# A change to a kernel

A Trainium2 kernel in raw Bass. Each change is traced through the code before it is run; then its result is given, and at the end why.

## The inputs

From the reference program:

~~~python
kernel_name = 'mk_macaron_d1_jaxref_r4_000b4e'
~~~

The reference program's inputs, by name, type and shape:

~~~text
L0_attn_x: float32 [4, 1024, 512]
L0_attn_wq: float32 [512, 512]
L0_attn_wk: float32 [512, 512]
L0_attn_wv: float32 [512, 512]
L0_attn_wo: float32 [512, 512]
L0_attn_inv_freq: float32 [16]
L0_ffn_W1: float32 [2048, 512]
L0_ffn_W2: float32 [512, 2048]
L0_ffn_W3: float32 [2048, 512]
~~~

## The kernel

This version passes the check below. Parts that the changes do not touch are left out, as marked.

~~~python
from contextlib import ExitStack
import numpy as np
import concourse.bass as bass
from concourse import mybir
FP32 = mybir.dt.float32
FP32R = mybir.dt.float32r
ALU = mybir.AluOpType
ACT = mybir.ActivationFunctionType
AX = mybir.AxisListType
B, S, D, HID = 4, 1024, 512, 2048
HEADS = 16
HD = D // HEADS
NF = HD // 2
P = 128
TOK = 512
TILES = B * S // TOK
SUBS = TOK // P
KT = D // P
HT = HID // P
POS = S // P
EPS = 1e-5
# ... lines 22 to 28 stand in the diff
    def mark(self, ins):
        ins.then_inc(self.sem, 1)
        self.k += 1
        return self.start + self.k
def wide(ap, dim, n):
    shape = list(ap.shape)
    shape[dim] = n
    return ap.broadcast_to(shape)
def build(nc, x, up_raw, w2t, attn_raw, inv_freq, hadamard, identity, out):
    ctx = ExitStack()
    with ctx:
        def sb(name, shape, dt=FP32):
            return ctx.enter_context(nc.sbuf_tensor(name, shape, dt))
        def sem(name):
            return ctx.enter_context(nc.semaphore(name))
        up_pairs = nc.dram_tensor("up_pairs", [HT, P, 2 * 2 * KT * P], FP32).ap()
        down_pairs = nc.dram_tensor("down_pairs", [HT, P, 2 * D], FP32).ap()
        w_attn = sb("w_attn", [P, 4, 2, KT, D], FP32R)
        w_up = sb("w_up", [P, 2, 2, 2, KT, P], FP32R)
        w_down = sb("w_down", [P, 2, 2, D], FP32R)
        xt = [sb(f"xt{i}", [P, 2, KT, TOK], FP32R) for i in range(2)]
        hid = sb("hid", [P, 2, 2, TOK], FP32R)
        gated = sb("gated", [P, 2, TOK])
        x_in = sb("x_in", [P, SUBS, D])
        x_mid = sb("x_mid", [P, SUBS, D])
        x_out = sb("x_out", [P, SUBS, D])
        tok = sb("tok", [P, 4 * SUBS, D])
        prod = sb("prod", [P, 2, 2 * HEADS * HD])
        scores = sb("scores", [P, HEADS, HEADS])
        head_max = sb("head_max", [P, HEADS])
        head_sum = sb("head_sum", [P, HEADS])
        cos_t = sb("cos_t", [P, TILES * SUBS, NF])
        sin_t = sb("sin_t", [P, TILES * SUBS, NF])
        ident = sb("ident", [P, P])
        hada = sb("hada", [P, P])
# ... lines 64 to 67 left out
        eps = sb("eps", [P, SUBS])
        mixed = sb("mixed", [P, HEADS, HD])
        carrier = sb("carrier", [P, 64])
# ... lines 71 to 90 stand in the diff
        s_up_hi = sem("s_up_hi")
        s_up_lo = sem("s_up_lo")
        s_wattn = sem("s_wattn")
        s_up_done = sem("s_up_done")
        s_silu = sem("s_silu")
        s_h = sem("s_h")
        s_hid_hi = sem("s_hid_hi")
        s_hid_lo = sem("s_hid_lo")
        s_down_done = sem("s_down_done")
        s_added = sem("s_added")
# ... lines 101 to 103 left out
        s_ln = sem("s_ln")
        s_xt_ps = sem("s_xt_ps")
        s_xt_hi = sem("s_xt_hi")
        s_xt_lo = sem("s_xt_lo")
        s_wo = sem("s_wo")
        s_x2 = sem("s_x2")
        s_mid = sem("s_mid")
# ... lines 111 to 113 left out
        s_v = sem("s_v")
        s_shift = sem("s_shift")
        s_exp = sem("s_exp")
        s_attn = sem("s_attn")
        s_dve = sem("s_dve")
# ... lines 119 to 124 stand in the diff
        def _(sp):
            def up_slot(u):
                return w_up[:, u].rearrange("p a b c d -> p (a b c d)").bitcast(FP32)
            def down_slot(u):
# ... lines 129 to 160 stand in the diff
                sp.wait_ge(s_up_lo, j + 1)
                sp.dma_start(up_pairs[j], up_slot(u)).then_inc(s_up_stored[u], 16)
            for u in range(2):
                sp.wait_ge(s_up_stored[u], 8 * HT)
            def load_up(j, u):
                sp.dma_start(up_slot(u), slab(up_pairs, j)).then_inc(s_up_loaded[u], 16)
            def load_down(j, u):
                sp.dma_start(down_slot(u), slab(down_pairs, j)).then_inc(s_down_loaded[u], 16)
            def weights(b):
                with sp.Fori(0, HT // 2) as jj:
                    for u in range(2):
                        sp.wait_ge(s_up_done, HT * b + 2 * jj + u - 1)
# ... lines 173 to 221 stand in the diff
                            pe.wait_ge(s_up_hi, j + 1)
                            pe.wait_ge(s_up_lo, j + 1)
                        else:
                            pe.wait_ge(s_up_loaded[u], 16 * (HT // 2 * (b - 1) + jj + 1))
# ... lines 226 to 257 stand in the diff
                                   w_attn[:, m, 0, k, :], w_attn[:, m, 1, k, :], k == 0, k == KT - 1)
                return ins
            def qkv(i, X, ln, build, first):
                pe.wait_ge(s_xt_lo, 4 * (build + 1))
                for s in range(SUBS):
                    if s < 2:
                        if not first:
                            pe.wait_ge(s_x2, SUBS * (i - 1) + 2 * s + 2)
                    else:
                        pe.wait_ge(s_rope, SUBS * i + s - 1)
                    for m in (Q, K):
                        ins = project(m, gu[:, 2 * (s % 2) + m, :], X, s)
                    ins.then_inc(s_qk, 1)
                    if s == 1 and not first:
                        pe.wait_ge(s_ln, ln + 1)
                        transposes(lambda t: 12 + t, acc, range(KT))
# ... lines 274 to 286 stand in the diff
                    ins = nc.tensor.transpose(gu[:, k, s * P:(s + 1) * P], x_mid[:, s, k * P:(k + 1) * P], ident[:])
                ins.then_inc(s_xt_ps, 1)
            pe.wait_ge(s_xt_lo, 4)
            ffn(0, xt[0], False, first_block=True)
            pe.wait_ge(s_ln, 2)
            transposes(lambda s: 12 + s, acc, range(KT))
            pe.wait_ge(s_wattn, 4)
            qkv(0, xt[0], None, 1, True)
# ... lines 295 to 303 stand in the diff
                pe.wait_ge(s_xt_lo, 4 * e)
                ffn(2 * i - 1, xt[0], True, lambda: pe.wait_ge(s_attn, SUBS * i), lambda s: 2 * s)
                wo(i, e)
                pe.wait_ge(s_ln, l + 1)
                transposes(lambda s: 12 + s, acc, range(KT))
                qkv(i, xt[0], l + 1, e + 1, False)
                pe.wait_ge(s_xt_lo, 4 * (e + 3))
                pe.wait_ge(s_v, SUBS * (i + 1))
                ffn(2 * i, xt[1], not last, lambda: pe.wait_ge(s_ln, l + 3), lambda s: 12 + s)
            with pe.Fori(1, LAST) as i:
# ... lines 314 to 374 stand in the diff
                if wait:
                    act.wait_ge(s_up_done, n - 1)
                    act.wait_ge(s_up_stored[u], 16 * jj)
                nc.scalar.activation(w_up[:, u, 0].rearrange("p a b c -> p (a b c)"), prod[:, u, :], ACT.Copy).then_inc(s_up_hi, 1)
            up_high(0, 0, 0, False)
# ... lines 380 to 427 stand in the diff
            nc.gpsimd.memset(eps[:], EPS).then_inc(s_tabs, 1)
            nc.gpsimd.iota(scores[:].rearrange("p a b -> p (a b)")[:, 0:POS], pattern=[[P, POS]], base=0,
                           channel_multiplier=1, allow_small_or_imprecise_dtypes=True).then_inc(s_tabs, 1)
            pool.wait_ge(s_tabs, 3)
            def inverse_root(l):
                pool.wait_ge(s_var, l + 1)
                nc.gpsimd.tensor_tensor(rstd[:], mean_var[:, :, 1], eps[:], ALU.add).then_inc(s_eps, 1)
# ... lines 435 to 447 stand in the diff
            chain = Count(s_dve)
            def link(ins):
                dve.wait_ge(s_dve, chain.mark(ins))
            places = iter(range(1, 64))
            def small_copy():
                at = next(places)
                return nc.vector.tensor_copy(carrier[:, at:at + 1], carrier[:, 0:1])
# ... lines 455 to 493 stand in the diff
                if isinstance(slot, int):
                    return heads(tok[:, slot, :])
                return tok[:, bass.ds(slot, 1), :].rearrange("p o (h d) -> p (o h) d", h=HEADS)
            def qk_piece(s, g, half):
# ... lines 498 to 501 left out
            def pv_piece(s, g, half):
# ... lines 503 to 507 left out
            def qk_sum(g, half):
                return nc.vector.tensor_reduce(scores[:, 2 * g:2 * g + 2, :],
                                               prod[:, half, :].rearrange("p (h t d) -> p h t d", h=2, t=HEADS), AX.X, ALU.add)
            def pv_sum(s, g, half):
                return nc.vector.tensor_reduce(mixed[:, 2 * g:2 * g + 2, :],
                                               prod[:, half, :].rearrange("p (h d t) -> p h d t", h=2, d=HD), AX.X, ALU.add)
# ... lines 514 to 518 left out
            def row_sums(c):
                dve.wait_ge(s_exp, c + 1)
                dve.wait_ge(s_attn, c)
                link(nc.vector.tensor_reduce(head_sum[:], scores[:], AX.X, ALU.add))
# ... lines 523 to 567 stand in the diff
                x1, x2 = src[:, :, :, 0], src[:, :, :, 1]
                dst = tok[:, 2 * s:2 * s + 2, :].rearrange("p m (h e f) -> p (m h) e f", h=HEADS, e=2)
# ... lines 570 to 577 left out
                dve.wait_ge(s_dve, chain.start + chain.k)
                at = []
                for r, part, a, t in ((0, 0, x1, cos_t), (0, 1, x2, sin_t), (1, 0, x1, sin_t), (1, 1, x2, cos_t)):
                    ins = nc.vector.tensor_tensor(tmp(r, part), a, table(t), ALU.mult)
                    at.append(chain.mark(ins))
                dve.wait_ge(s_dve, at[1])
                nc.vector.tensor_tensor(dst[:, :, 0, :], tmp(0, 0), tmp(0, 1), ALU.subtract)
# ... lines 585 to 598 stand in the diff
            C1 = 6.28125
            C2 = float(np.float32(np.round((TWO_PI - C1) * 2.0 ** 21) / 2.0 ** 21))
            C3 = float(np.float32(TWO_PI - C1 - C2))
            LIMIT = float(np.float32(3.1415925))
            for table, quarter in ((sin_t, 0.0), (cos_t, 0.25)):
# ... lines 604 to 609 left out
                link(nc.vector.scalar_tensor_tensor(r, turns, -C3, r, ALU.mult, ALU.add))
                if quarter:
# ... lines 612 to 644 stand in the diff
            dve.wait_ge(s_trig, 2 * B)
            for s in range(SUBS):
                rope(0, s)
# ... lines 648 to 668 stand in the diff
                dve.wait_ge(s_freq_out, 16 * i)
                after_attention(i, l + 1)
                rope(i, 0)
                rope(i, 1)
                xt_low(xt[1], acc, e + 2)
                rope(i, 2)
                rope(i, 3)
                if not last:
                    dve.wait_ge(s_x, 16 * (i + 2))
                    layer_norm(x_in, normed, l + 2)
                carry(s_v, SUBS * (i + 1))
# ... lines 680 to 702 stand in the diff
        h = np.block([[h, h], [h, -h]]).astype(np.float32)
    return h
# ... lines 705 to 726 left out
~~~

## The check

Each version is built for the chip and then run in the instruction-level simulator with its race detector on. The run must end, and the outputs must be finite and agree with the reference within bounds. A version can fail by a data race, a semaphore race, a deadlock, NaN or inf, wrong values, a read of memory that it has not written, or a refusal by the build. The simulator fills memory that was never written with NaN and refuses most reads of bytes that still belong to an earlier tile. The race detector takes semaphore waits and drains, with what follows from them, as order. Queue order serves between TensorE's matmuls and transposes, except in the row-tile case below; on another engine it does not order a compute instruction's write after an earlier compute instruction's read, whatever the distance. It also counts as data races, when nothing orders them, two engines on one PSUM bank and 32-partition quadrant, reads included; two matmuls from different row tiles of one tiling mode into one bank and quadrant; and two Pool instructions in which different Q7 cores both read or both write the same 16 partitions, the cores being counted from each operand's start partition. A wait on an engine's compute instruction covers its earlier compute instructions. Most reads of SBUF or PSUM bytes last written under another tensor's name are refused, padding included.

## Change 1, to the kernel above

~~~diff
--- before.py
+++ after.py
@@ -22,7 +22,8 @@
 DOWN_SCALE = 0.5 / float(np.sqrt(HID))
 SCORE_SCALE = 1.0 / float(np.sqrt(HD))
 Q, K, V, O = range(4)
-ADDS_TILE = 4
+W2_CUTS = 4
+CUT = D // W2_CUTS
 class Count:
     def __init__(self, sem):
         self.sem, self.start, self.k = sem, 0, 0
@@ -71,20 +72,22 @@
         minus_half = sb("minus_half", [P, SUBS])
         acc = ctx.enter_context(nc.psum_tensor("acc", [P, SUBS, TOK], FP32))
         gu = ctx.enter_context(nc.psum_tensor("gu", [P, 4, TOK], FP32))
-        s_const = sem("s_const")
-        s_w2 = sem("s_w2")
+        s_ident = sem("s_ident")
+        s_hada = sem("s_hada")
+        s_w2 = [sem(f"s_w2_{c}") for c in range(W2_CUTS)]
         s_x = sem("s_x")
         s_attn_raw = [sem(f"s_attn_raw{m}") for m in range(4)]
         s_up_raw = [sem(f"s_up_raw{i}") for i in range(2)]
         s_up_loaded = [sem(f"s_up_loaded{i}") for i in range(2)]
         s_down_loaded = [sem(f"s_down_loaded{i}") for i in range(2)]
         s_up_stored = [sem(f"s_up_stored{i}") for i in range(2)]
-        s_down_stored = [sem(f"s_down_stored{i}") for i in range(2)]
+        s_down_stored = [sem(f"s_down_stored{i}") for i in range(KT)]
         s_freq_out = sem("s_freq_out")
         s_tabs = sem("s_tabs")
         s_trig = sem("s_trig")
         s_angle = sem("s_angle")
         s_fwht = sem("s_fwht")
+        s_fwht_pool = sem("s_fwht_pool")
         s_had_ps = sem("s_had_ps")
         s_down_hi = sem("s_down_hi")
         s_down_lo = sem("s_down_lo")
@@ -119,6 +122,12 @@
         s_pool = sem("s_pool")
         block = ctx.enter_context(nc.Block())
         LAST = TILES - 1
+        HALVES = (range(0, 2), range(2, 4))
+        ALL = range(SUBS)
+        def columns(subs):
+            return slice(subs[0] * P, (subs[-1] + 1) * P)
+        EVEN = ((3, 3, 2), (1, 3, 2, 2, 0))
+        DENSE = ((4, 4), (4, 4))
         x_v = x.rearrange("(i s p) d -> i p s d", p=P, s=SUBS)
         out_v = out.rearrange("(i s p) d -> i p s d", p=P, s=SUBS)
         @block.sync
@@ -129,32 +138,35 @@
                 return w_down[:, u].rearrange("p a n -> p (a n)").bitcast(FP32)
             def slab(pairs, j):
                 return pairs[bass.ds(j, 1)].rearrange("o p n -> p (o n)")
-            sp.dma_start(tok[:], w2t.rearrange("a p n -> p a n")).then_inc(s_w2, 16)
-            sp.dma_start(hada[:], hadamard).then_inc(s_const, 16)
-            sp.dma_start(ident[:], identity).then_inc(s_const, 16)
+            sp.dma_start(x_in[:], x_v[0]).then_inc(s_x, 16)
+            sp.dma_start(ident[:], identity).then_inc(s_ident, 16)
+            for c in (W2_CUTS - 1, *range(W2_CUTS - 1)):
+                sp.dma_start(tok[:, :, c * CUT:(c + 1) * CUT],
+                             w2t[:, :, c * CUT:(c + 1) * CUT].rearrange("a p n -> p a n")).then_inc(s_w2[c], 16)
+                if c == 0:
+                    for j in range(2):
+                        sp.dma_start(prod[:, j, :], up_raw[j]).then_inc(s_up_raw[j], 16)
+            sp.dma_start(hada[:], hadamard).then_inc(s_hada, 16)
             sp.dma_start(freq[:], wide(inv_freq.rearrange("(a f) -> a f", a=1), 0, P)).then_inc(s_freq_out, 16)
-            sp.dma_start(x_in[:], x_v[0]).then_inc(s_x, 16)
-            for j in range(2):
-                sp.dma_start(prod[:, j, :], up_raw[j]).then_inc(s_up_raw[j], 16)
             for a in range(HT):
                 sp.wait_ge(s_down_hi, a + 1)
                 sp.wait_ge(s_down_lo, a + 1)
-                sp.dma_start(down_pairs[a], down_slot(a % 2)).then_inc(s_down_stored[a % 2], 16)
-            for u in range(2):
-                sp.wait_ge(s_down_stored[u], 8 * HT)
+                sp.dma_start(down_pairs[a].rearrange("p (a n) -> p a n", a=2), xt[1][:, :, a % KT, :].bitcast(FP32))\
+                  .then_inc(s_down_stored[a % KT], 16)
+                if a == 1:
+                    for u in range(2):
+                        sp.wait_ge(s_down_stored[u], 16)
+                        sp.dma_start(down_slot(u), down_pairs[u]).then_inc(s_down_loaded[u], 16)
+            for u in range(KT):
+                sp.wait_ge(s_down_stored[u], 16 * HT // KT)
             for m in range(4):
                 sp.dma_start(tok[:, 4 * m:4 * m + 4, :], attn_raw[m]).then_inc(s_attn_raw[m], 16)
-            for j in range(2):
-                sp.dma_start(down_slot(j), down_pairs[j]).then_inc(s_down_loaded[j], 16)
             with sp.Fori(0, HT // 2 - 1) as jj:
                 for u in range(2):
                     sp.wait_ge(s_up_hi, 2 * jj + u + 1)
                     sp.wait_ge(s_up_lo, 2 * jj + u + 1)
                     sp.dma_start(slab(up_pairs, 2 * jj + u), up_slot(u)).then_inc(s_up_stored[u], 16)
-                    sp.dma_start(prod[:, u, :],
-                                 slab(up_raw, 2 * jj + u + 2)).then_inc(s_up_raw[u], 16)
-                    sp.wait_ge(s_down_done, 2 * jj + u + 1)
-                    sp.dma_start(down_slot(u), slab(down_pairs, 2 * jj + u + 2)).then_inc(s_down_loaded[u], 16)
+                    sp.dma_start(prod[:, u, :], slab(up_raw, 2 * jj + u + 2)).then_inc(s_up_raw[u], 16)
             for u in range(2):
                 j = HT - 2 + u
                 sp.wait_ge(s_up_hi, j + 1)
@@ -173,49 +185,35 @@
                         load_up(2 * jj + u, u)
                         sp.wait_ge(s_down_done, HT * b + 2 * jj + u - 1)
                         load_down(2 * jj + u, u)
-            sp.wait_ge(s_mid, 1)
-            sp.dma_start(x_in[:], x_v[1]).then_inc(s_x, 16)
-            def iteration(i, last):
-                weights(2 * i - 1)
-                if not last:
-                    sp.wait_ge(s_mid, i + 1)
-                    sp.dma_start(x_in[:].rearrange("p s d -> p s d"),
-                                 x_v[bass.ds(i + 1, 1)].rearrange("o p s d -> p (o s) d")).then_inc(s_x, 16)
-                weights(2 * i)
-                sp.wait_ge(s_added, SUBS * (2 * i + 1))
-                sp.dma_start(out_v[bass.ds(i - 1, 1)].rearrange("o p s d -> p (o s) d"), x_out[:]).then_inc(s_freq_out, 16)
-            with sp.Fori(1, LAST) as i:
-                iteration(i, False)
-            iteration(LAST, True)
-            weights(2 * TILES - 1)
-            sp.wait_ge(s_added, SUBS * 2 * TILES)
-            sp.dma_start(out_v[LAST], x_out[:]).then_inc(s_freq_out, 16)
-            sp.wait_ge(s_freq_out, 16 * (TILES + 1))
+            with sp.Fori(1, 2 * TILES + 1) as b:
+                weights(b)
         @block.tensor
         def _(pe):
             def products(o, w_hi, w_lo, m_hi, m_lo, first, last):
                 nc.tensor.matmul(o, w_hi, m_hi, start=first, stop=False)
                 nc.tensor.matmul(o, w_hi, m_lo, start=False, stop=False)
                 return nc.tensor.matmul(o, w_lo, m_hi, start=False, stop=last)
-            def up(n, u, X):
+            def up(n, u, X, cols):
                 for w in range(2):
                     for k in range(KT):
-                        ins = products(gu[:, 2 * u + w, :], w_up[:, u, 0, w, k, :], w_up[:, u, 1, w, k, :],
-                                       X[:, 0, k, :], X[:, 1, k, :], k == 0, k == KT - 1)
+                        ins = products(gu[:, 2 * u + w, cols], w_up[:, u, 0, w, k, :], w_up[:, u, 1, w, k, :],
+                                       X[:, 0, k, cols], X[:, 1, k, cols], k == 0, k == KT - 1)
                 ins.then_inc(s_up_done, 1)
-            def down(n, u, first, last):
+            def down(n, u, subs, first, last):
                 pe.wait_ge(s_hid_lo, n + 1)
-                for s in range(SUBS):
+                for s in subs:
                     ins = products(acc[:, s, :], hid[:, u, 0, s * P:(s + 1) * P], hid[:, u, 1, s * P:(s + 1) * P],
                                    w_down[:, u, 0, :], w_down[:, u, 1, :], first, last)
                 ins.then_inc(s_down_done, 1)
-            def transposes(src, bank, ks):
+            def transposes(src, bank, ks, subs=range(SUBS)):
                 for k in ks:
-                    for s in range(SUBS):
+                    for s in subs:
                         ins = nc.tensor.transpose(bank[:, k, s * P:(s + 1) * P], tok[:, src(s), k * P:(k + 1) * P], ident[:])
                     ins.then_inc(s_xt_ps, 1)
-            def ffn(b, X, build, before_build=None, src=None, first_block=False):
+            def ffn(b, X, build, before_build=None, src=None, first_block=False, subs=range(SUBS), build_subs=range(SUBS),
+                    added=None):
                 n0 = HT * b
+                cols = slice(subs[0] * P, (subs[-1] + 1) * P)
                 def slabs(j, jj, u, kind):
                     if kind == "up":
                         if first_block:
@@ -226,32 +224,33 @@
                     else:
                         pe.wait_ge(s_down_loaded[u], 16 * (HT // 2 * b + jj + 1))
                 slabs(0, 0, 0, "up")
-                up(n0, 0, X)
+                up(n0, 0, X, cols)
                 slabs(1, 0, 1, "up")
-                up(n0 + 1, 1, X)
+                up(n0 + 1, 1, X, cols)
                 if not first_block:
-                    pe.wait_ge(s_added, SUBS * b)
+                    pe.wait_ge(s_added, SUBS * b if added is None else added)
                 else:
+                    hadamard_products()
                     pe.wait_ge(s_down_lo, HT)
                     pe.wait_ge(s_down_hi, HT)
                 slabs(0, 0, 0, "down")
-                down(n0, 0, True, False)
+                down(n0, 0, subs, True, False)
                 with pe.Fori(1, HT // 2) as jj:
                     for u in range(2):
                         slabs(2 * jj + u, jj, u, "up")
                         pe.wait_ge(s_h, n0 + 2 * jj + u - 1)
-                        up(n0 + 2 * jj + u, u, X)
+                        up(n0 + 2 * jj + u, u, X, cols)
                         v = 1 - u
                         slabs(2 * jj + u - 1, jj - v, v, "down")
-                        down(n0 + 2 * jj + u - 1, v, False, False)
+                        down(n0 + 2 * jj + u - 1, v, subs, False, False)
                 if build:
                     before_build()
                     pe.wait_ge(s_h, n0 + HT - 1)
-                    transposes(src, gu, (0, 1))
+                    transposes(src, gu, (0, 1), build_subs)
                     pe.wait_ge(s_h, n0 + HT)
-                    transposes(src, gu, (2, 3))
+                    transposes(src, gu, (2, 3), build_subs)
                 slabs(HT - 1, HT // 2 - 1, 1, "down")
-                down(n0 + HT - 1, 1, False, True)
+                down(n0 + HT - 1, 1, subs, False, True)
             def project(m, o, X, s):
                 for k in range(KT):
                     ins = products(o, X[:, 0, k, s * P:(s + 1) * P], X[:, 1, k, s * P:(s + 1) * P],
@@ -274,13 +273,16 @@
                 for s in range(SUBS):
                     pe.wait_ge(s_rope, SUBS * i + s // 2 + 3)
                     project(V, gu[:, s, :], X, s).then_inc(s_v_ps, 1)
-            pe.wait_ge(s_const, 32)
-            pe.wait_ge(s_fwht, 1)
-            for a in range(HT):
-                if a >= 4:
-                    pe.wait_ge(s_down_hi, a - 3)
-                    pe.wait_ge(s_down_lo, a - 3)
-                nc.tensor.matmul(acc[:, a % 4, :], hada[:], tok[:, a, :], start=True, stop=True).then_inc(s_had_ps, 1)
+            def hadamard_products():
+                pe.wait_ge(s_hada, 16)
+                pe.wait_ge(s_fwht, 1)
+                pe.wait_ge(s_fwht_pool, 1)
+                for a in range(HT):
+                    if a >= 4:
+                        pe.wait_ge(s_down_hi, a - 3)
+                        pe.wait_ge(s_down_lo, a - 3)
+                    nc.tensor.matmul(acc[:, a % 4, :], hada[:], tok[:, a, :], start=True, stop=True).then_inc(s_had_ps, 1)
+            pe.wait_ge(s_ident, 16)
             pe.wait_ge(s_ln, 1)
             for k in range(KT):
                 for s in range(SUBS):
@@ -295,9 +297,9 @@
             pe.wait_ge(s_ln, 3)
             pe.wait_ge(s_v, SUBS)
             transposes(lambda s: 12 + s, gu, range(KT))
-            def wo(i, build):
+            def wo(i, build, subs=range(SUBS)):
                 pe.wait_ge(s_xt_lo, 4 * (build + 1))
-                for s in range(SUBS):
+                for s in subs:
                     project(O, gu[:, s, :], xt[1], s).then_inc(s_wo, 1)
             def iteration(i, last):
                 e, l = 3 + 4 * (i - 1), 3 + 3 * (i - 1)
@@ -314,61 +316,52 @@
                 iteration(i, False)
             iteration(LAST, True)
             e, l = 3 + 4 * LAST - 1, 3 + 3 * LAST - 1
-            pe.wait_ge(s_attn, SUBS * TILES)
+            pe.wait_ge(s_attn, SUBS * LAST + 2)
             pe.wait_ge(s_h, HT * (2 * TILES - 1))
-            transposes(lambda s: 2 * s, gu, range(KT))
-            wo(TILES, e)
-            pe.wait_ge(s_ln, l + 1)
-            pe.wait_ge(s_added, SUBS * (2 * TILES - 1))
-            transposes(lambda s: 12 + s, acc, range(KT))
-            pe.wait_ge(s_xt_lo, 4 * (e + 2))
-            pe.wait_ge(s_x2, SUBS * TILES)
-            ffn(2 * TILES - 1, xt[1], False)
+            transposes(lambda s: 2 * s, gu, range(KT), HALVES[0])
+            for half, subs in enumerate(HALVES):
+                wo(TILES, e + 2 * half, subs)
+                pe.wait_ge(s_ln, l + half + 1)
+                pe.wait_ge(s_added, SUBS * (2 * TILES - 1) + 2 * half)
+                transposes(lambda s: 12 + s, acc, range(KT), subs)
+                pe.wait_ge(s_xt_lo, 4 * (e + 2 * half + 2))
+                pe.wait_ge(s_x2, SUBS * LAST + 2 * (half + 1))
+                ffn(2 * TILES - 1 + half, xt[0], half == 0, lambda: pe.wait_ge(s_attn, SUBS * TILES), lambda s: 2 * s,
+                    subs=subs, build_subs=HALVES[1], added=SUBS * (2 * TILES - 1) + 2 * half)
         @block.scalar
         def _(act):
-            def silu(n, u, wait):
+            def silu(n, u, wait, cols=columns(ALL)):
                 act.wait_ge(s_up_done, n + 1)
                 if wait:
                     act.wait_ge(s_hid_lo, n - 1)
-                nc.scalar.activation(gated[:, u, :], gu[:, 2 * u, :], ACT.Silu).then_inc(s_silu, 1)
-            def hid_high(n, u, wait):
+                nc.scalar.activation(gated[:, u, cols], gu[:, 2 * u, cols], ACT.Silu).then_inc(s_silu, 1)
+            def hid_high(n, u, wait, cols=columns(ALL)):
                 act.wait_ge(s_h, n + 1)
                 if wait:
                     act.wait_ge(s_down_done, n - 1)
-                nc.scalar.activation(hid[:, u, 0, :], gated[:, u, :], ACT.Copy).then_inc(s_hid_hi, 1)
-            def xt_high(X, bank, build):
+                nc.scalar.activation(hid[:, u, 0, cols], gated[:, u, cols], ACT.Copy).then_inc(s_hid_hi, 1)
+            def xt_high(X, bank, build, cols=columns(ALL)):
                 for k in range(KT):
                     act.wait_ge(s_xt_ps, 4 * build + k + 1)
-                    nc.scalar.activation(X[:, 0, k, :], bank[:, k, :], ACT.Copy).then_inc(s_xt_hi, 1)
-            def ffn(b, attention):
-                n0 = HT * b
+                    nc.scalar.activation(X[:, 0, k, cols], bank[:, k, cols], ACT.Copy).then_inc(s_xt_hi, 1)
+            def ffn(b, attention, plan=EVEN, subs=ALL):
+                n0, cols = HT * b, columns(subs)
                 if attention is None:
                     with act.Fori(0, HT // 2) as jj:
                         for u in range(2):
-                            silu(n0 + 2 * jj + u, u, True)
-                            hid_high(n0 + 2 * jj + u, u, True)
+                            silu(n0 + 2 * jj + u, u, True, cols)
+                            hid_high(n0 + 2 * jj + u, u, True, cols)
                 else:
-                    with act.Fori(0, 2) as h:
-                        for j in range(HT // 2):
-                            silu(n0 + 8 * h + j, j % 2, True)
-                            hid_high(n0 + 8 * h + j, j % 2, True)
-                            if j == HT // 4:
+                    steps = len(plan[0]) + len(plan[1])
+                    with act.Fori(0, HT // steps) as h:
+                        for j in range(steps):
+                            silu(n0 + steps * h + j, j % 2, True, cols)
+                            hid_high(n0 + steps * h + j, j % 2, True, cols)
+                            if j == len(plan[0]):
                                 exp(attention + h)
             def exp(c):
                 act.wait_ge(s_shift, c + 1)
                 nc.scalar.activation(scores[:], scores[:], ACT.Exp, scale=SCORE_SCALE).then_inc(s_exp, 1)
-            act.wait_ge(s_angle, 1)
-            nc.scalar.activation(sin_t[:, 0:POS], sin_t[:, 0:POS], ACT.Sin).then_inc(s_trig, 1)
-            nc.scalar.activation(cos_t[:, 0:POS], cos_t[:, 0:POS], ACT.Sin).then_inc(s_trig, 1)
-            act.wait_ge(s_trig, 2)
-            for r in range(1, B):
-                nc.scalar.activation(sin_t[:, r * POS:(r + 1) * POS], sin_t[:, 0:POS], ACT.Copy).then_inc(s_trig, 1)
-                nc.scalar.activation(cos_t[:, r * POS:(r + 1) * POS], cos_t[:, 0:POS], ACT.Copy).then_inc(s_trig, 1)
-            for a in range(HT):
-                act.wait_ge(s_had_ps, a + 1)
-                if a >= 2:
-                    act.wait_ge(s_down_stored[a % 2], 16 * (a // 2))
-                nc.scalar.activation(w_down[:, a % 2, 0, :], acc[:, a % 4, :], ACT.Copy, scale=DOWN_SCALE).then_inc(s_down_hi, 1)
             xt_high(xt[0], gu, 0)
             def up_high(n, jj, u, wait):
                 act.wait_ge(s_up_raw[u], 16 * (jj + 1))
@@ -380,48 +373,83 @@
             up_high(1, 0, 1, False)
             for u in range(2):
                 silu(u, u, False)
+            for a in range(HT):
+                act.wait_ge(s_had_ps, a + 1)
+                if a >= KT:
+                    act.wait_ge(s_down_stored[a % KT], 16 * (a // KT))
+                nc.scalar.activation(xt[1][:, 0, a % KT, :], acc[:, a % 4, :], ACT.Copy, scale=DOWN_SCALE).then_inc(s_down_hi, 1)
+            for u in range(2):
                 hid_high(u, u, False)
+            act.wait_ge(s_angle, 1)
+            nc.scalar.activation(sin_t[:, 0:POS], sin_t[:, 0:POS], ACT.Sin).then_inc(s_trig, 1)
+            nc.scalar.activation(cos_t[:, 0:POS], cos_t[:, 0:POS], ACT.Sin).then_inc(s_trig, 1)
+            act.wait_ge(s_trig, 2)
+            for r in range(1, B):
+                nc.scalar.activation(sin_t[:, r * POS:(r + 1) * POS], sin_t[:, 0:POS], ACT.Copy).then_inc(s_trig, 1)
+                nc.scalar.activation(cos_t[:, r * POS:(r + 1) * POS], cos_t[:, 0:POS], ACT.Copy).then_inc(s_trig, 1)
+            for u in range(KT):
+                act.wait_ge(s_down_stored[u], 16 * HT // KT)
             with act.Fori(1, HT // 2) as jj:
                 for u in range(2):
                     up_high(2 * jj + u, jj, u, True)
                     silu(2 * jj + u, u, True)
                     hid_high(2 * jj + u, u, True)
+                    act.dma_start(w_down[:, u].rearrange("p a n -> p (a n)").bitcast(FP32),
+                                  down_pairs[bass.ds(2 * jj + u, 1)].rearrange("o p n -> p (o n)")).then_inc(s_down_loaded[u], 16)
             def move_x(i):
                 act.wait_ge(s_added, SUBS * (2 * i) if not isinstance(i, int) or i > 0 else SUBS)
                 act.wait_ge(s_ln, 3 + 3 * (i - 1) + 1 if not isinstance(i, int) or i > 0 else 2)
                 if not isinstance(i, int) or i > 0:
                     act.wait_ge(s_x2, SUBS * i)
                 nc.scalar.activation(x_mid[:], x_in[:], ACT.Copy).then_inc(s_mid, 1)
+            def load_x(i):
+                act.wait_ge(s_mid, i)
+                act.dma_start(x_in[:], x_v[i] if isinstance(i, int) else
+                              x_v[bass.ds(i, 1)].rearrange("o p s d -> p (o s) d")).then_inc(s_x, 16)
+            def store_out(i):
+                act.wait_ge(s_added, SUBS * (2 * i + 3))
+                act.dma_start(out_v[i] if isinstance(i, int) else
+                              out_v[bass.ds(i, 1)].rearrange("o p s d -> p (o s) d"), x_out[:]).then_inc(s_freq_out, 16)
             def values(i):
                 for s in range(SUBS):
                     act.wait_ge(s_v_ps, SUBS * i + s + 1)
                     nc.scalar.activation(tok[:, 8 + s, :], gu[:, s, :], ACT.Copy).then_inc(s_v, 1)
             xt_high(xt[0], acc, 1)
             move_x(0)
+            load_x(1)
             values(0)
             xt_high(xt[0], gu, 2)
-            for c in range(2):
-                exp(c)
-            def iteration(i, last):
+            def iteration(i, first, last):
                 e = 3 + 4 * (i - 1)
-                ffn(2 * i - 1, SUBS * (i - 1) + 2)
+                if first:
+                    ffn(1, 0, DENSE)
+                else:
+                    ffn(2 * i - 1, SUBS * (i - 1) + 2)
                 xt_high(xt[1], gu, e)
                 xt_high(xt[0], acc, e + 1)
                 move_x(i)
+                if not last:
+                    load_x(i + 1)
                 xt_high(xt[1], acc, e + 2)
                 values(i)
                 ffn(2 * i, SUBS * i)
                 if not last:
                     xt_high(xt[0], gu, e + 3)
-            with act.Fori(1, LAST) as i:
-                iteration(i, False)
-            iteration(LAST, True)
-            for c in (SUBS * TILES - 2, SUBS * TILES - 1):
-                exp(c)
+                store_out(i - 1)
+            iteration(1, True, False)
+            with act.Fori(2, LAST) as i:
+                iteration(i, False, False)
+            iteration(LAST, False, True)
             e = 3 + 4 * LAST - 1
-            xt_high(xt[1], gu, e)
-            xt_high(xt[1], acc, e + 1)
-            ffn(2 * TILES - 1, None)
+            for half, subs in enumerate(HALVES):
+                cols = columns(subs)
+                xt_high(xt[1], gu, e + 2 * half, cols)
+                xt_high(xt[0], acc, e + 2 * half + 1, cols)
+                ffn(2 * TILES - 1 + half, None if half else SUBS * LAST + 2, EVEN, subs)
+            for half, subs in enumerate(HALVES):
+                act.wait_ge(s_added, SUBS * (2 * TILES - 1) + 2 * (half + 1))
+                act.dma_start(out_v[LAST][:, subs[0]:subs[-1] + 1, :], x_out[:, subs[0]:subs[-1] + 1, :]).then_inc(s_freq_out, 16)
+            act.wait_ge(s_freq_out, 16 * (TILES + 2))
         @block.gpsimd
         def _(pool):
             nc.gpsimd.memset(minus_half[:], -0.5).then_inc(s_tabs, 1)
@@ -435,13 +463,30 @@
                 pool.wait_ge(s_eps, l + 1)
                 nc.gpsimd.tensor_tensor(rstd[:], rstd[:], minus_half[:], ALU.pow).then_inc(s_rstd, 1)
             inverse_root(0)
+            c = W2_CUTS - 1
+            pool.wait_ge(s_w2[c], 16)
+            sums = x_out[:].rearrange("p s n -> p (s n)")[:, 0:HT // 2 * CUT].rearrange("p (t n) -> p t n", n=CUT)
+            steps = 0
+            for st in (1, 2, 4, 8):
+                v = tok[:, :, c * CUT:(c + 1) * CUT].rearrange("p (g e t) n -> p g e t n", e=2, t=st)
+                for g in range(HT // (2 * st)):
+                    a, b = v[:, g, 0], v[:, g, 1]
+                    nc.gpsimd.tensor_tensor(sums[:, g * st:(g + 1) * st], a, b, ALU.add).then_inc(s_pool, 1)
+                    nc.gpsimd.tensor_tensor(b, a, b, ALU.subtract).then_inc(s_pool, 1)
+                    steps += 2
+                pool.wait_ge(s_pool, steps)
+                for g in range(HT // (2 * st)):
+                    nc.gpsimd.tensor_copy(v[:, g, 0], sums[:, g * st:(g + 1) * st]).then_inc(s_pool, 1)
+                    steps += 1
+                pool.wait_ge(s_pool, steps)
+            nc.gpsimd.memset(eps[:], EPS).then_inc(s_fwht_pool, 1)
             for m in range(4):
                 pool.wait_ge(s_attn_raw[m], 16)
                 raw = tok[:, 4 * m:4 * m + 4, :]
                 nc.gpsimd.tensor_copy(w_attn[:, m, 0], raw).then_inc(s_pool, 1)
-                pool.wait_ge(s_pool, m + 1)
+                pool.wait_ge(s_pool, steps + m + 1)
                 nc.gpsimd.tensor_tensor(w_attn[:, m, 1], raw, w_attn[:, m, 0].bitcast(FP32), ALU.subtract).then_inc(s_wattn, 1)
-            with pool.Fori(1, 3 + 3 * LAST) as l:
+            with pool.Fori(1, 4 + 3 * LAST) as l:
                 inverse_root(l)
         @block.vector
         def _(dve):
@@ -455,39 +500,38 @@
             def carry(sem, value):
                 dve.wait_ge(sem, value)
                 small_copy()
-            def h_and_low(n, u, wait, between, wait_dve=True):
+            def h_and_low(n, u, between, cols=columns(ALL)):
                 dve.wait_ge(s_silu, n + 1)
-                nc.vector.tensor_tensor(gated[:, u, :], gated[:, u, :], gu[:, 2 * u + 1, :], ALU.mult).then_inc(s_h, 1)
+                nc.vector.tensor_tensor(gated[:, u, cols], gated[:, u, cols], gu[:, 2 * u + 1, cols], ALU.mult).then_inc(s_h, 1)
                 between()
                 dve.wait_ge(s_hid_hi, n + 1)
-                nc.vector.tensor_tensor(hid[:, u, 1, :], gated[:, u, :], hid[:, u, 0, :].bitcast(FP32), ALU.subtract)\
+                nc.vector.tensor_tensor(hid[:, u, 1, cols], gated[:, u, cols], hid[:, u, 0, cols].bitcast(FP32), ALU.subtract)\
                     .then_inc(s_hid_lo, 1)
-            def xt_low(X, bank, build):
+            def xt_low(X, bank, build, cols=columns(ALL)):
                 for k in range(KT):
                     dve.wait_ge(s_xt_hi, 4 * build + k + 1)
-                    nc.vector.tensor_tensor(X[:, 1, k, :], bank[:, k, :], X[:, 0, k, :].bitcast(FP32), ALU.subtract)\
+                    nc.vector.tensor_tensor(X[:, 1, k, cols], bank[:, k, cols], X[:, 0, k, cols].bitcast(FP32), ALU.subtract)\
                         .then_inc(s_xt_lo, 1)
             def l_is_later(l):
                 return not isinstance(l, int) or l > 0
-            def layer_norm(src, dst, l):
-                for s in range(SUBS):
+            def layer_norm(src, dst, l, subs=ALL):
+                for s in subs:
                     at = chain.mark(nc.vector.bn_stats(stats[:, s, :], src[:, s, :]))
                 carry(s_dve, at)
                 if l_is_later(l):
                     carry(s_ln, l)
-                for s in range(SUBS):
+                for s in subs:
                     ins = nc.vector.bn_aggr(mean_var[:, s, :], stats[:, s, :])
                 ins.then_inc(s_var, 1)
                 dve.wait_ge(s_rstd, l + 1)
-                for s in range(SUBS):
+                for s in subs:
                     ins = nc.vector.tensor_scalar(dst(s), src[:, s, :], mean_var[:, s, 0:1], rstd[:, s:s + 1],
                                                   ALU.subtract, ALU.mult)
                 ins.then_inc(s_ln, 1)
-            def add_sums(b, src, dst):
+            def add_sums(b, x, subs=ALL):
                 dve.wait_ge(s_down_done, HT * (b + 1))
-                for s in range(SUBS):
-                    ins = nc.vector.tensor_tensor(dst[:, s, :], src[:, s, :], acc[:, s, :], ALU.add)
-                    ins.then_inc(s_added, 1)
+                for s in subs:
+                    nc.vector.tensor_tensor(x[:, s, :], x[:, s, :], acc[:, s, :], ALU.add).then_inc(s_added, 1)
             def heads(ap):
                 return ap.rearrange("p (h d) -> p h d", h=HEADS)
             def tok_at(slot):
@@ -523,45 +567,55 @@
                 chain.mark(nc.vector.reciprocal(head_sum[:], head_sum[:]))
             PIECES = HEADS // 2
             CHAIN_SUB = 4 * PIECES + 3
-            def attention_sub(s, c, step):
+            def attention_sub(s, c, plan, step):
                 free = [chain.start + chain.k] * 2
-                for j in range(HT // 2):
-                    g = 2 * (j % 4)
-                    at = []
-                    piece = qk_piece if j < 4 else pv_piece
-                    def first():
-                        dve.wait_ge(s_dve, free[0])
-                        at.append(chain.mark(piece(s, g, 0)))
-                    if j == HT // 4:
+                made = []
+                units = iter(range(2 * PIECES))
+                def products_of(u):
+                    half = u % 2
+                    dve.wait_ge(s_dve, free[half])
+                    piece = qk_piece if u < PIECES else pv_piece
+                    made.append((u, chain.mark(piece(s, u % PIECES, half))))
+                def sum_of_oldest():
+                    u, at = made.pop(0)
+                    half = u % 2
+                    dve.wait_ge(s_dve, at)
+                    free[half] = chain.mark(qk_sum(u, half) if u < PIECES else pv_sum(s, u % PIECES, half))
+                    return free[half]
+                for j, n in enumerate(plan[0] + plan[1]):
+                    scored = j == len(plan[0])
+                    mine = [next(units) for _ in range(n)]
+                    if scored:
                         step(j, lambda: None)
                         row_sums(c)
-                        first()
                     else:
-                        step(j, first)
-                    dve.wait_ge(s_dve, free[1])
-                    at.append(chain.mark(piece(s, g + 1, 1)))
-                    for half in range(2):
-                        dve.wait_ge(s_dve, at[half])
-                        done = free[half] = chain.mark(qk_sum(g + half, half) if j < 4 else pv_sum(s, g + half, half))
-                    if j == HT // 4 - 1:
+                        step(j, lambda: products_of(mine.pop(0)) if mine else None)
+                    if mine and (made or scored):
+                        products_of(mine.pop(0))
+                    while made:
+                        done = sum_of_oldest()
+                        if mine:
+                            products_of(mine.pop(0))
+                    if j == len(plan[0]) - 1:
                         shift(done, c)
-                    if j == HT // 2 - 1:
-                        dve.wait_ge(s_dve, done)
-                        nc.vector.tensor_tensor(tok_at(2 * s), mixed[:], wide(head_sum[:, :, None], 2, HD),
-                                                ALU.mult).then_inc(s_attn, 1)
-            def ffn(b, subs, c):
-                n0 = HT * b
-                if subs is None:
+                assert next(units, None) is None
+                dve.wait_ge(s_dve, done)
+                nc.vector.tensor_tensor(tok_at(2 * s), mixed[:], wide(head_sum[:, :, None], 2, HD), ALU.mult).then_inc(s_attn, 1)
+            def ffn(b, first_sub, c, plan=EVEN, subs=ALL):
+                n0, cols = HT * b, columns(subs)
+                if first_sub is None:
                     with dve.Fori(0, HT // 2) as jj:
                         for u in range(2):
-                            h_and_low(n0 + 2 * jj + u, u, True, lambda: None)
+                            h_and_low(n0 + 2 * jj + u, u, lambda: None, cols)
                     return
+                steps = len(plan[0]) + len(plan[1])
                 start = chain.start + chain.k
-                with dve.Fori(0, 2) as h:
+                with dve.Fori(0, HT // steps) as h:
                     chain.start, chain.k = start + CHAIN_SUB * h, 0
-                    attention_sub(h + subs, c + h, lambda j, between: h_and_low(n0 + 8 * h + j, j % 2, True, between))
+                    attention_sub(h + first_sub, c + h, plan,
+                                  lambda j, between: h_and_low(n0 + steps * h + j, j % 2, between, cols))
                     assert chain.k == CHAIN_SUB, chain.k
-                chain.start, chain.k = start + 2 * CHAIN_SUB, 0
+                chain.start, chain.k = start + HT // steps * CHAIN_SUB, 0
             def rope(i, s):
                 dve.wait_ge(s_qk, SUBS * i + s + 1)
                 src = gu[:, 2 * (s % 2):2 * (s % 2) + 2, :].rearrange("p m (h f e) -> p (m h) f e", h=HEADS, e=2)
@@ -585,14 +639,42 @@
                 dve.wait_ge(s_dve, at[3])
                 link(nc.vector.tensor_tensor(dst[:, :, 1, :], tmp(1, 0), tmp(1, 1), ALU.add))
                 small_copy().then_inc(s_rope, 1)
+            def up_low(n, u):
+                dve.wait_ge(s_up_hi, n + 1)
+                nc.vector.tensor_tensor(w_up[:, u, 1].rearrange("p a b c -> p (a b c)"), prod[:, u, :],
+                                        w_up[:, u, 0].rearrange("p a b c -> p (a b c)").bitcast(FP32), ALU.subtract).then_inc(s_up_lo, 1)
             link(nc.vector.memset(carrier[:, 0:1], 0.0))
             dve.wait_ge(s_x, 16)
             layer_norm(x_in, lambda s: x_mid[:, s, :], 0)
+            xt_low(xt[0], gu, 0)
+            for c in range(W2_CUTS - 1):
+                dve.wait_ge(s_w2[c], 16)
+                for st in (1, 2, 4, 8):
+                    v = tok[:, :, c * CUT:(c + 1) * CUT].rearrange("p (g e t) n -> p g e t n", e=2, t=st)
+                    a, b = v[:, :, 0], v[:, :, 1]
+                    link(nc.vector.tensor_tensor(b, a, b, ALU.subtract))
+                    for g in range(HT // 2 // st if st < 8 else 1) if st not in (1, 8) else (None,):
+                        if g is None:
+                            ga, gb = (a[:, :, 0], b[:, :, 0]) if st == 1 else (a[:, 0], b[:, 0])
+                        else:
+                            ga, gb = a[:, g], b[:, g]
+                        chain.mark(nc.vector.scalar_tensor_tensor(ga, ga, 2.0, gb, ALU.mult, ALU.subtract))
+                    dve.wait_ge(s_dve, chain.start + chain.k)
+            small_copy().then_inc(s_fwht, 1)
+            up_low(0, 0)
+            up_low(1, 1)
+            for a in range(HT):
+                dve.wait_ge(s_down_hi, a + 1)
+                nc.vector.scalar_tensor_tensor(xt[1][:, 1, a % KT, :], acc[:, a % 4, :], DOWN_SCALE,
+                                               xt[1][:, 0, a % KT, :].bitcast(FP32), ALU.mult, ALU.subtract).then_inc(s_down_lo, 1)
+            for u in range(2):
+                h_and_low(u, u, lambda: None)
             dve.wait_ge(s_freq_out, 16)
             dve.wait_ge(s_tabs, 3)
             pos = scores[:].rearrange("p a b -> p (a b)")[:, 0:POS]
-            angle = gated[:, 0, 0:POS * NF].rearrange("p (a b) -> p a b", a=POS)
-            turns = gated[:, 1, 0:POS * NF].rearrange("p (a b) -> p a b", a=POS)
+            spare = mixed[:].rearrange("p a b -> p (a b)")
+            angle = spare[:, 0:POS * NF].rearrange("p (a b) -> p a b", a=POS)
+            turns = spare[:, POS * NF:2 * POS * NF].rearrange("p (a b) -> p a b", a=POS)
             link(nc.vector.tensor_tensor(angle, wide(pos[:, :, None], 2, NF), wide(freq[:, None, :], 1, POS), ALU.mult))
             MAGIC = 1.5 * 2.0 ** 23
             TWO_PI = 2.0 * np.pi
@@ -612,33 +694,14 @@
                     link(nc.vector.tensor_scalar(r, r, float(np.pi / 2), None, ALU.add))
                 link(nc.vector.tensor_scalar(r, r, LIMIT, -LIMIT, ALU.min, ALU.max))
             small_copy().then_inc(s_angle, 1)
-            dve.wait_ge(s_w2, 16)
-            for st in (1, 2, 4, 8):
-                v = tok[:].rearrange("p (g e t) n -> p g e (t n)", e=2, t=st)
-                a, b = v[:, :, 0, :], v[:, :, 1, :]
-                link(nc.vector.tensor_tensor(b, a, b, ALU.subtract))
-                link(nc.vector.scalar_tensor_tensor(a, a, 2.0, b, ALU.mult, ALU.subtract))
-            small_copy().then_inc(s_fwht, 1)
-            for a in range(HT):
-                dve.wait_ge(s_down_hi, a + 1)
-                nc.vector.scalar_tensor_tensor(w_down[:, a % 2, 1, :], acc[:, a % 4, :], DOWN_SCALE,
-                                               w_down[:, a % 2, 0, :].bitcast(FP32), ALU.mult, ALU.subtract).then_inc(s_down_lo, 1)
-            xt_low(xt[0], gu, 0)
-            def up_low(n, u):
-                dve.wait_ge(s_up_hi, n + 1)
-                nc.vector.tensor_tensor(w_up[:, u, 1].rearrange("p a b c -> p (a b c)"), prod[:, u, :],
-                                        w_up[:, u, 0].rearrange("p a b c -> p (a b c)").bitcast(FP32), ALU.subtract).then_inc(s_up_lo, 1)
-            up_low(0, 0)
-            up_low(1, 1)
-            for u in range(2):
-                h_and_low(u, u, False, lambda: None)
             with dve.Fori(1, HT // 2) as jj:
                 for u in range(2):
                     up_low(2 * jj + u, u)
-                    h_and_low(2 * jj + u, u, True, lambda: None)
-            normed = lambda s: tok[:, 12 + s, :]
+                    h_and_low(2 * jj + u, u, lambda: None)
+            def normed(s):
+                return tok[:, 12 + s, :]
             dve.wait_ge(s_wattn, 4)
-            add_sums(0, x_in, x_in)
+            add_sums(0, x_in)
             dve.wait_ge(s_added, SUBS)
             layer_norm(x_in, normed, 1)
             xt_low(xt[0], acc, 1)
@@ -648,21 +711,22 @@
             dve.wait_ge(s_x, 32)
             layer_norm(x_in, normed, 2)
             xt_low(xt[0], gu, 2)
-            dve.wait_ge(s_v, SUBS)
-            for s in range(2):
-                attention_sub(s, s, lambda j, between: between())
-            def after_attention(i, l):
+            carry(s_v, SUBS)
+            def after_attention(i, l, subs=ALL):
                 dve.wait_ge(s_mid, i)
-                for s in range(SUBS):
+                for s in subs:
                     dve.wait_ge(s_wo, SUBS * (i - 1) + s + 1)
                     nc.vector.tensor_tensor(x_out[:, s, :], x_mid[:, s, :], gu[:, s, :], ALU.add).then_inc(s_x2, 1)
-                dve.wait_ge(s_x2, SUBS * i)
-                layer_norm(x_out, normed, l)
-            def iteration(i, last):
+                dve.wait_ge(s_x2, SUBS * (i - 1) + subs[-1] + 1)
+                layer_norm(x_out, normed, l, subs)
+            def iteration(i, first, last):
                 e, l = 3 + 4 * (i - 1), 3 + 3 * (i - 1)
-                ffn(2 * i - 1, 2, SUBS * (i - 1) + 2)
+                if first:
+                    ffn(1, 0, 0, DENSE)
+                else:
+                    ffn(2 * i - 1, 2, SUBS * (i - 1) + 2)
                 xt_low(xt[1], gu, e)
-                add_sums(2 * i - 1, x_in, x_in)
+                add_sums(2 * i - 1, x_in)
                 dve.wait_ge(s_added, SUBS * 2 * i)
                 layer_norm(x_in, normed, l)
                 xt_low(xt[0], acc, e + 1)
@@ -680,23 +744,26 @@
                 ffn(2 * i, 0, SUBS * i)
                 if not last:
                     xt_low(xt[0], gu, e + 3)
-                add_sums(2 * i, x_out, x_out)
+                add_sums(2 * i, x_out)
+            iteration(1, True, False)
             start = chain.start + chain.k
             PER = 3 * SUBS + 4 * CHAIN_SUB + 5 * SUBS
-            with dve.Fori(1, LAST) as i:
-                chain.start, chain.k = start + PER * (i - 1), 0
-                iteration(i, False)
-            chain.start, chain.k = start + PER * (LAST - 1), 0
-            iteration(LAST, True)
-            for s in range(2, SUBS):
-                attention_sub(s, SUBS * LAST + s, lambda j, between: between())
+            with dve.Fori(2, LAST) as i:
+                chain.start, chain.k = start + PER * (i - 2), 0
+                iteration(i, False, False)
+            chain.start, chain.k = start + PER * (LAST - 2), 0
+            iteration(LAST, False, True)
             e, l = 3 + 4 * LAST - 1, 3 + 3 * LAST - 1
-            xt_low(xt[1], gu, e)
-            dve.wait_ge(s_freq_out, 16 * TILES)
-            after_attention(TILES, l)
-            xt_low(xt[1], acc, e + 1)
-            ffn(2 * TILES - 1, None, None)
-            add_sums(2 * TILES - 1, x_out, x_out)
+            for half, subs in enumerate(HALVES):
+                cols = columns(subs)
+                xt_low(xt[1], gu, e + 2 * half, cols)
+                if half:
+                    add_sums(2 * TILES - 1, x_out, HALVES[0])
+                dve.wait_ge(s_freq_out, 16 * TILES)
+                after_attention(TILES, l + half, subs)
+                xt_low(xt[0], acc, e + 2 * half + 1, cols)
+                ffn(2 * TILES - 1 + half, None if half else 2, SUBS * LAST + 2, EVEN, subs)
+            add_sums(2 * TILES, x_out, HALVES[1])
 def hadamard_128():
     h = np.ones((1, 1), np.float32)
     while h.shape[0] < P:
~~~

### Trace

1. The diff in order.
 - Constants: `ADDS_TILE` goes, and `W2_CUTS = 4` and `CUT = 128` come.
 - Semaphores: `s_ident`, `s_hada`, four `s_w2`, four `s_down_stored` and `s_fwht_pool`.
 - Sync: x loaded first, w2t in four column cuts of `tok`, down pairs stored from `xt[1]` (four slots) instead of `w_down`, x and out DMAs moved to the scalar queue.
 - Tensor: Hadamard products moved into the first ffn over `acc`; column subsets `cols`; last block split into `HALVES`.
 - Scalar: Hadamard high halves into `xt[1]`, trig later, `w_down` loads, `load_x`, `store_out`.
 - Pool: an FWHT over one column cut of `tok`, with scratch in `x_out`, and `inverse_root` one trip longer.
 - Vector: FWHT on three cuts, trig scratch moved to `mixed`, attention plans `EVEN` and `DENSE`, halves at the end.

2. Start-up order. Sync loads `x_in`, `ident`, then cuts 3, 0, 1, 2, each with its own semaphore. Vector waits `s_x` 16, runs `layer_norm(…, 0)`, and Pool serves it through `inverse_root(0)`. Tensor waits `s_ident` and `s_ln` 1 and transposes into `gu`. Scalar and Vector split that into `xt[0]`. No wait here depends on a later step.

3. Does the moved Hadamard stage deadlock? Vector does its FWHT, then `up_low(0,0)` and `up_low(1,1)`, then waits `s_down_hi`. Tensor runs `up(0)` and `up(1)` after those, then `hadamard_products()`. Scalar runs `silu` 0 and 1, then the high halves. Each party reaches the matching step; `hid_high` comes after the sixteen products, and Vector's `h_and_low` does too. It does not hang.

4. Are the `xt[1]` slots reused safely? For a = 4 Scalar waits `s_down_stored[0]` at 16, the store of a = 0. Vector's low half waits `s_down_hi` 5, which follows that wait. For a = 15 the wait is 48 on slot 3, the third store there. Tensor's product a = 4 into bank 0 waits `s_down_hi` 1 and `s_down_lo` 1, so both readers of the bank are done. The first `down` waits both at 16. These places are ordered.

5. `w_down` loads. Sync loads pairs 0 and 1 after their stores reach 16. Scalar loads pair 2 after `hid_high(2)`, which waits `s_down_done` 1, so slot 0 is free. Pair 15 follows `s_down_done` 14, the last use of slot 1. Tensor asks 16 * (jj + 1). Scalar also waits 64 on each of the four store semaphores, matching four stores per slot. The counts agree.

6. Vector's FWHT. `link(…subtract…)` waits for the write of `b` before any `a` is rewritten. The following instructions touch disjoint groups: 1 instruction at st 1, 4 at st 2, 2 at st 4, 1 at st 8. A wait on `chain.start + chain.k` ends each stage. The in-place rewrite of `a` comes after the earlier read of `a`, because `link` waits for that instruction. Closed.

7. Pool's FWHT. The cut is `tok[:, :, 384:512]`; Vector holds columns 0 to 383, so the two engines do not meet. `sums` takes 8 * 128 = 1024 of the 2048 elements per partition of `x_out`, which nothing earlier uses. Operands are SBUF, legal for Pool. The loop body is:
 `tensor_tensor(sums[…], a, b, ALU.add).then_inc(s_pool, 1)`
 `tensor_tensor(b, a, b, ALU.subtract).then_inc(s_pool, 1)`
 At st = 1, g = 0, the add reads `tok[:, 0, 384:512]` and `tok[:, 1, 384:512]`. The subtract that follows writes `tok[:, 1, 384:512]`. Does anything order that write after the add's read?

8. The increments for these two are s_pool 1 and 2. The first `pool.wait_ge(s_pool, steps)` stands after the g loop, at steps = 16. No wait sits between the add and the subtract of one g. The Trainium skill's GPSIMD page says that completion gates only whatever waits on the instruction's semaphore and does not hold back the next Pool instruction. The check does not take Pool queue order for a write after an earlier read. The pair is therefore unordered: a read of `b` and a write of the same bytes. At st = 8 the same happens for rows 8 to 15 as one pair. With 8 + 4 + 2 + 1 = 15 groups, the pattern stands 15 times, on every schedule.

9. Could another engine supply the order? The only semaphore touched in the loop is `s_pool`, and nobody else answers it between the two instructions. Nothing closes the question in step 7. The rest of the stage is guarded: the copies from `sums` follow the wait at 16, and the next stage's writes of `sums` follow the wait at 24.

10. Remaining places. `memset(eps[:])` follows the last s_pool wait, and `inverse_root(0)` had waited `s_eps`, so its read of `eps` is done. The trig scratch in `mixed` is rewritten by attention only after long linked chains. `DENSE` has 8 steps of two pieces each, 16 units; `EVEN` sums to 8 + 8 = 16 as well. The products per sub are 16, plus 16 sums and 3 others, equal to `CHAIN_SUB` = 35. The last blocks wait `s_added` 28 and 30, matching two adds per half. `inverse_root` covers l up to 12: with LAST = 3, `e`/`l` give l = 11 and 12, within `Fori(1, 13)`.

11. Weighing. Start-up order, slots and counts hold up where printed. The Pool add followed at once by an in-place subtract over `b` has no wait between, and it is met early, before the Hadamard products. The forecast is a data race reported on `tok`.

Verdict before the run: it fails with a data race (chance of passing: 12 in 100).

### Result

The version passed the check.

## Why change 1 passed

A near version failed with a semaphore race:

~~~text
SemaphoreRace: PE (I-220) waits for semaphore $100 s_const >= 16, which can be met by SP (I-53) (incremented it to 16) and also by SP (I-60) (incremented it to 32): on hardware the wait may pass after either.
~~~

From that version to this one:

~~~diff
--- before.py
+++ after.py
@@ -73,5 +73,6 @@
         acc = ctx.enter_context(nc.psum_tensor("acc", [P, SUBS, TOK], FP32))
         gu = ctx.enter_context(nc.psum_tensor("gu", [P, 4, TOK], FP32))
-        s_const = sem("s_const")
+        s_ident = sem("s_ident")
+        s_hada = sem("s_hada")
         s_w2 = [sem(f"s_w2_{c}") for c in range(W2_CUTS)]
         s_x = sem("s_x")
@@ -139,5 +140,5 @@
                 return pairs[bass.ds(j, 1)].rearrange("o p n -> p (o n)")
             sp.dma_start(x_in[:], x_v[0]).then_inc(s_x, 16)
-            sp.dma_start(ident[:], identity).then_inc(s_const, 16)
+            sp.dma_start(ident[:], identity).then_inc(s_ident, 16)
             for c in (W2_CUTS - 1, *range(W2_CUTS - 1)):
                 sp.dma_start(tok[:, :, c * CUT:(c + 1) * CUT],
@@ -146,5 +147,5 @@
                     for j in range(2):
                         sp.dma_start(prod[:, j, :], up_raw[j]).then_inc(s_up_raw[j], 16)
-            sp.dma_start(hada[:], hadamard).then_inc(s_const, 16)
+            sp.dma_start(hada[:], hadamard).then_inc(s_hada, 16)
             sp.dma_start(freq[:], wide(inv_freq.rearrange("(a f) -> a f", a=1), 0, P)).then_inc(s_freq_out, 16)
             for a in range(HT):
@@ -274,5 +275,5 @@
                     project(V, gu[:, s, :], X, s).then_inc(s_v_ps, 1)
             def hadamard_products():
-                pe.wait_ge(s_const, 32)
+                pe.wait_ge(s_hada, 16)
                 pe.wait_ge(s_fwht, 1)
                 pe.wait_ge(s_fwht_pool, 1)
@@ -282,5 +283,5 @@
                         pe.wait_ge(s_down_lo, a - 3)
                     nc.tensor.matmul(acc[:, a % 4, :], hada[:], tok[:, a, :], start=True, stop=True).then_inc(s_had_ps, 1)
-            pe.wait_ge(s_const, 16)
+            pe.wait_ge(s_ident, 16)
             pe.wait_ge(s_ln, 1)
             for k in range(KT):
~~~

The place that could most easily have broken is the pair of constant loads. In the kernel before the change both `ident` and `hada` raised `s_const`, and the only printed wait on it asked for 32, the total of both. The change splits that need: the first transposes now want `ident` alone, while the Hadamard products come later.

The near version kept one semaphore and put `pe.wait_ge(s_const, 16)` before the transposes. Its message says that this wait can be met by either DMA, the one that took `s_const` to 16 or the one that took it to 32. The Trainium skill's DMA page gives the hardware reason: two DMAs in flight on one semaphore can fill each other's count, so 16 need not mean that `ident` has landed.

Here `s_ident` and `s_hada` have one increment of 16 each, and the waits `pe.wait_ge(s_ident, 16)` and `pe.wait_ge(s_hada, 16)` can each be met by one DMA only.

The Pool add and subtract that the forecast blamed drew no report. Both operands start at the same partition, so each Q7 core touches only its own partitions, and the GPSIMD page says that a core starts the next instruction as soon as it finishes its share of this one. Whether this is why the checker accepts the pair is open; no run isolates it.

The trace in hindsight. The weighing in step 11 went wrong; step 7 only raises the question. Step 8 took "does not hold back the next Pool instruction" to leave the add's read of `b` open against `nc.gpsimd.tensor_tensor(b, a, b, ALU.subtract)`. The same GPSIMD passage limits that hazard to partitions served by a different core. `a`, `b` and `sums` all use the full partition range, so the same core reads and then rewrites each byte. The written check says that queue order on an engine other than TensorE does not order a write after an earlier read; the pass shows only that this Pool pair drew no report.

Step 2 named the wait on `s_ident` but did not ask why the semaphore had been split, which is where the near version failed. Two loads with waits at different stages would have shown it.

Step 10 miscounts `DENSE`: `((4, 4), (4, 4))` is 4 steps of four pieces, not 8 of two. The total of 16 units still holds. It also takes LAST as 3, but `TILES = B * S // TOK` is 8, so LAST is 7: the last blocks wait `s_added` 60 and 62, not 28 and 30, and the last `l` are 23 and 24 within `Fori(1, 25)`, not 11 and 12 within `Fori(1, 13)`. The match of waits and counts still holds.

To carry over. When one wait on the total of two DMAs is split into an early and a late wait, check that each load has its own semaphore, or that the increment which the early wait does not count is ordered after that wait or after the increment it counts. Between back-to-back Pool instructions with no wait, check, besides the bytes they share, whether different Q7 cores both read or both write the same 16 partitions.
